# A change to a kernel

A Trainium2 kernel in Tile for eight cores. Each change is traced through the code before it is run; then its result is given, and at the end why.

## The inputs

From the reference program:

~~~python
kernel_name = 'mk_xattn_seq_d1_seqx_r4_68bafb'
~~~

The reference program's inputs, by name, type and shape, before any split over the cores:

~~~text
x: bfloat16 [8, 256, 256]
ctx_1024: bfloat16 [8, 77, 256]
L0_xattn_sa_wq: bfloat16 [256, 256]
L0_xattn_sa_bq: bfloat16 [256]
L0_xattn_sa_wk: bfloat16 [256, 256]
L0_xattn_sa_bk: bfloat16 [256]
L0_xattn_sa_wv: bfloat16 [256, 256]
L0_xattn_sa_bv: bfloat16 [256]
L0_xattn_sa_wo: bfloat16 [256, 256]
L0_xattn_sa_bo: bfloat16 [256]
L0_xattn_ca_wq: bfloat16 [256, 256]
L0_xattn_ca_bq: bfloat16 [256]
L0_xattn_ca_wk: bfloat16 [256, 256]
L0_xattn_ca_bk: bfloat16 [256]
L0_xattn_ca_wv: bfloat16 [256, 256]
L0_xattn_ca_bv: bfloat16 [256]
L0_xattn_ca_wo: bfloat16 [256, 256]
L0_xattn_ca_bo: bfloat16 [256]
L0_xattn_ln1_g: bfloat16 [256]
L0_xattn_ln1_b: bfloat16 [256]
L0_xattn_ln2_g: bfloat16 [256]
L0_xattn_ln2_b: bfloat16 [256]
L0_xattn_ln3_g: bfloat16 [256]
L0_xattn_ln3_b: bfloat16 [256]
L0_xattn_router_w: bfloat16 [256, 8]
L0_xattn_router_b: bfloat16 [8]
L0_xattn_e_w1: bfloat16 [8, 256, 1024]
L0_xattn_e_b1: bfloat16 [8, 1024]
L0_xattn_e_w2: bfloat16 [8, 1024, 256]
L0_xattn_e_b2: bfloat16 [8, 256]
~~~

## The kernel

This version passes the check below.

~~~python
import contextlib
import concourse.bass as bass
from concourse import mybir
F32 = mybir.dt.float32
BF16 = mybir.dt.bfloat16
U32 = mybir.dt.uint32
AF = mybir.ActivationFunctionType
ALU = mybir.AluOpType
P = 128
D = 256
H = 16
HD = 16
S = 256
SE = 77
E = 8
FF = 1024
PRE = "L0_xattn_"
LAG = 4
NF = 6
NY = 4
DIRECT = [0, 2, 2, 1, 1, 1, 1, 1]
WARM = 0.107
PE_SCALE = 0.62
def input_shard_spec():
    c = ("core_a", "core_b", "hbm")
    return {"x": (c, None, None), "ctx_1024": (c, None, None)}
def kernel(tc, ins, outs):
    nc = tc.nc
    W = {k[len(PRE):]: v for k, v in ins.items() if k.startswith(PRE)}
    out = outs[0]
    with contextlib.ExitStack() as es:
        cp = es.enter_context(tc.tile_pool(name="const", bufs=1))
        wp = es.enter_context(tc.tile_pool(name="work", bufs=2))
        ps = es.enter_context(tc.tile_pool(name="ps", bufs=2, space=bass.MemoryType.PSUM))
        def bank(tag, dt=F32):
            return ps.tile([P, 2048 // (4 if dt == F32 else 2)], dt, name=tag, tag=tag, bufs={"st": 4, "b": 3}[tag])
        wz = cp.tile([P, P], BF16, name="wz")
        with tc.high_priority():
            nc.vector.memset(wz[:], 0.0)
        wb = ps.tile([P, 512], F32, name="wb", tag="wb", bufs=1)
        def keep_warm():
            nc.tensor.matmul(wb[:, 0:P], lhsT=wz[:], rhs=wz[:], start=True, stop=True)
        wst, rows, bc = {}, {}, {}
        def load_w(n, eng):
            t = cp.tile([P, 2, D], BF16, name="w_" + n)
            eng.dma_start(out=t[:], in_=W[n][:, :].rearrange("(c p) n -> p c n", p=P))
            wst[n] = t
        def load_row(n, eng, width=D):
            t = cp.tile([1, width], BF16, name="row_" + n)
            eng.dma_start(out=t[:], in_=W[n][:].rearrange("(o d) -> o d", o=1))
            rows[n] = t
        cols = {}
        def load_col(n, eng):
            t = cp.tile([P, 2], BF16, name="col_" + n)
            with nc.allow_non_contiguous_dma(reason="256 elements"):
                eng.dma_start(out=t[:], in_=W[n][:].rearrange("(c p) -> p c", p=P))
            cols[n] = t
        def load_bc(n, eng):
            t = cp.tile([P, D], BF16, name="bc_" + n)
            eng.dma_start(out=t[:], in_=W[n][:].partition_broadcast(P))
            bc[n] = t
        ident = cp.tile([P, P], BF16, name="ident")
        mneg = cp.tile([P, 4, P], BF16, name="mneg")
        with tc.high_priority():
            nc.vector.memset(ident[:], 1.0)
            nc.gpsimd.affine_select(out=ident[:], in_=ident[:], pattern=[[1, P]], compare_op=ALU.is_equal,
                                    fill=0.0, base=0, channel_multiplier=-1)
            nc.vector.memset(mneg[:], 0.0)
            sel = nc.gpsimd.affine_select(out=mneg[:], in_=mneg[:], pattern=[[0, 4], [1, P]], compare_op=ALU.is_ge,
                                          fill=-1e30, base=0, channel_multiplier=-1)
        x_sb = [cp.tile([P, D], BF16, name=f"x{t}") for t in range(2)]
        ctx_sb = cp.tile([SE, D], BF16, name="ctx_sb")
        nc.sync.dma_start(out=x_sb[0][:], in_=ins["x"][0, 0:P, :])
        load_w("sa_wk", nc.scalar)
        load_w("sa_wq", nc.sync)
        load_col("sa_bk", nc.scalar)
        load_col("sa_bq", nc.scalar)
        nc.scalar.preload_act_table_set("natural_log_exp_and_others")
        load_w("sa_wv", nc.sync)
        load_bc("sa_bv", nc.scalar)
        nc.sync.dma_start(out=x_sb[1][:], in_=ins["x"][0, P:S, :])
        load_w("sa_wo", nc.sync)
        load_bc("sa_bo", nc.scalar)
        load_bc("ln1_g", nc.scalar)
        load_bc("ln1_b", nc.scalar)
        load_w("ca_wk", nc.sync)
        load_w("ca_wv", nc.sync)
        load_w("ca_wq", nc.sync)
        load_w("ca_wo", nc.sync)
        with tc.issue_after(sel.ins):
            nc.gpsimd.dma_start(out=ctx_sb[:], in_=ins["ctx_1024"][0])
            load_col("ca_bk", nc.gpsimd)
            load_bc("ca_bv", nc.gpsimd)
            load_col("ca_bq", nc.gpsimd)
            load_bc("ca_bo", nc.gpsimd)
            load_bc("ln2_g", nc.gpsimd)
            load_bc("ln2_b", nc.gpsimd)
            b1r = cp.tile([64, P], BF16, name="b1r")
            nc.gpsimd.dma_start(out=b1r[:], in_=W["e_b1"][:, :].flatten().rearrange("(r p) -> r p", p=P))
        par = cp.tile([P, 2], F32, name="par")
        ones = cp.tile([1, P], BF16, name="ones")
        nc.vector.memset(ones[:], 1.0)
        eps = cp.tile([P, 1], F32, name="eps")
        nc.vector.memset(eps[:], 1e-5)
        onesf = cp.tile([P, P], F32, name="onesf")
        nc.vector.memset(onesf[:], 1.0)
        shift = cp.tile([P, 1], F32, name="shift")
        nc.vector.memset(shift[:], -25.0)
        nhalf = cp.tile([P, 1], F32, name="nhalf")
        nc.vector.memset(nhalf[:], -0.5)
        for q in range(2):
            nc.vector.reduce_sum(out=par[:, q:q + 1], in_=ident[:].rearrange("p (a b j) -> p b a j", b=2, j=HD)[:, q],
                                 axis=mybir.AxisListType.XY)
        parb = cp.tile([P, 2, P], F32, name="parb")
        for q in range(2):
            nc.vector.tensor_copy(out=parb[:, q, :], in_=par[:, q:q + 1].broadcast_to([P, P]))
        iota8 = cp.tile([P, E], F32, name="iota8")
        nc.gpsimd.iota(iota8[:], pattern=[[1, E]], base=0, channel_multiplier=0, allow_small_or_imprecise_dtypes=True)
        rw = cp.tile([P, 2, E], BF16, name="rw")
        eb2 = cp.tile([E, D], BF16, name="eb2")
        def late_loads():
            nc.gpsimd.dma_start(out=rw[:], in_=W["router_w"][:, :].rearrange("(c p) n -> p c n", p=P))
            load_row("router_b", nc.gpsimd, E)
            nc.gpsimd.dma_start(out=eb2[:], in_=W["e_b2"][:, :])
            load_bc("ln3_g", nc.gpsimd)
            load_bc("ln3_b", nc.gpsimd)
        w1, w2 = [], []
        for e in range(E):
            w1.append(cp.tile([P, 2, FF], BF16, name=f"w1_{e}"))
            w2.append(cp.tile([P, 8, D], BF16, name=f"w2_{e}"))
            nc.sync.dma_start(out=w1[e][:], in_=W["e_w1"][e].rearrange("(c p) n -> p c n", p=P))
            nc.sync.dma_start(out=w2[e][:], in_=W["e_w2"][e].rearrange("(c p) n -> p c n", p=P))
        def copy(eng, o, i):
            if eng is nc.scalar:
                nc.scalar.copy(out=o, in_=i)
            else:
                eng.tensor_copy(out=o, in_=i)
        def transpose_to(name, src, n, tag):
            dst = cp.tile([P, 2, n], BF16, name=name)
            pt = bank(tag, BF16)
            for c in range(2):
                nc.tensor.transpose(pt[:, c * P:c * P + n], src[:, c * P:(c + 1) * P], ident[0:n, 0:n])
            nc.vector.tensor_copy(out=dst[:], in_=pt[:, 0:2 * P].rearrange("p (c q) -> p c q", q=P)[:, :, 0:n])
            return dst
        def proj_T(w, n, tag, actT):
            pq = bank(tag)
            for c in range(2):
                for k in range(2):
                    nc.tensor.matmul(pq[:, c * P:c * P + n], lhsT=w[:, k, c * P:(c + 1) * P], rhs=actT[:, k, :],
                                     start=(c == 0 and k == 0), stop=(c == 1 and k == 1))
            return pq[:, 0:2 * P].rearrange("p (c q) -> p c q", q=P)
        def evac_q(name, pq, b):
            r = cp.tile([P, 2, 2, P], BF16, name=name)
            for c in range(2):
                nc.vector.scalar_tensor_tensor(out=r[:, :, c, :], in0=pq[:, c:c + 1, :].broadcast_to([P, 2, P]), scalar=colf[b][:, c:c + 1],
                                               in1=parb[:], op0=ALU.add, op1=ALU.mult)
            return r
        last = [None]
        def normalize(name, o3, sums):
            Osb = cp.tile([P, D], BF16, name=name)
            rs = wp.tile([P, H], F32, name="rs")
            nc.vector.reciprocal(out=rs[:], in_=o3[:, :, HD])
            nc.vector.tensor_tensor(out=Osb[:].rearrange("p (h j) -> p h j", j=HD), in0=o3[:, :, 0:HD],
                                    in1=rs[:].unsqueeze(2).broadcast_to([P, H, HD]), op=ALU.mult)
            if sums is not None:
                nc.vector.tensor_copy(out=sums, in_=o3[:, :, HD])
            return Osb
        def attention_max(name, Q, parts, tag):
            op = bank(tag)
            o3 = op[:, 0:H * (HD + 1)].rearrange("p (h j) -> p h j", j=HD + 1)
            tot = sum(nk for _, _, nk, _ in parts)
            for h in range(H):
                c, i, par_ = h // 8, (h % 8) // 2, h % 2
                st = bank("st")
                off = 0
                for KT, V, nk, masked in parts:
                    if masked:
                        nc.tensor.matmul(st[:, off:off + nk], lhsT=mneg[:, 0, :], rhs=ident[:, 0:nk], start=(off == 0), stop=False)
                    nc.tensor.matmul(st[:, off:off + nk], lhsT=Q[32 * i:32 * i + 32, par_, c, :], rhs=KT[32 * i:32 * i + 32, c, :],
                                     start=(off == 0 and not masked), stop=(off + nk == tot))
                    off += nk
                nm = wp.tile([P, 1], F32, name="nm")
                nc.vector.reduce_max(out=nm[:], in_=st[:, 0:tot], axis=mybir.AxisListType.X)
                nc.vector.tensor_scalar_mul(out=nm[:], in0=nm[:], scalar1=-0.25)
                pe = wp.tile([P, S], BF16, name="pe")
                last[0] = nc.scalar.activation(out=pe[:, 0:tot], in_=st[:, 0:tot], func=AF.Exp, bias=nm[:], scale=0.25)
                off = 0
                pts = []
                for KT, V, nk, masked in parts:
                    pt = bank("st", BF16)
                    nc.tensor.transpose(pt[0:nk, 0:P], pe[:, off:off + nk], ident[:])
                    pT = wp.tile([P, P], BF16, name="pTm", bufs=4)
                    nc.vector.tensor_copy(out=pT[0:nk, :], in_=pt[0:nk, 0:P])
                    pts.append(pT)
                    off += nk
                for j, (KT, V, nk, masked) in enumerate(parts):
                    nc.tensor.matmul(o3[:, h, :], lhsT=pts[j][0:nk, :], rhs=V[0:nk, h, :], start=(j == 0), stop=(j == len(parts) - 1))
            return normalize(name, o3, None)
        def layernorm(src, g, b, dst, on_pool=False):
            st = wp.tile([P, 6], F32, name="st")
            nc.vector.bn_stats(out=st[:], in_=src)
            mv = wp.tile([P, 2], F32, name="mv")
            nc.vector.bn_aggr(out=mv[:], in_=st[:])
            rstd = wp.tile([P, 1], F32, name="rstd")
            if on_pool:
                ve = wp.tile([P, 1], F32, name="ve")
                nc.vector.tensor_scalar_add(out=ve[:], in0=mv[:, 1:2], scalar1=1e-5)
                nc.gpsimd.tensor_tensor(out=rstd[:], in0=ve[:], in1=nhalf[:], op=ALU.pow)
            else:
                lv = wp.tile([P, 1], F32, name="lv")
                nc.scalar.activation(out=lv[:], in_=mv[:, 1:2], func=AF.Ln, bias=eps[:], scale=1.0)
                nc.scalar.activation(out=rstd[:], in_=lv[:], func=AF.Exp, scale=-0.5)
            t_ = wp.tile([P, D], F32, name="lnt")
            nc.vector.scalar_tensor_tensor(out=t_[:], in0=src, scalar=mv[:, 0:1], in1=g[:], op0=ALU.subtract, op1=ALU.mult)
            nc.vector.scalar_tensor_tensor(out=dst, in0=t_[:], scalar=rstd[:], in1=b[:], op0=ALU.mult, op1=ALU.add)
        def out_proj_ln(name, Osb, wo, bo, resid, g, b, tag, on_pool=False):
            OT = transpose_to(name + "_OT", Osb, P, tag)
            po = bank(tag)
            nc.tensor.matmul(po[:, 0:D], lhsT=ident[:], rhs=resid[:], start=True, stop=False)
            nc.tensor.matmul(po[:, 0:D], lhsT=ident[:], rhs=bo[:], start=False, stop=False)
            for c in range(2):
                nc.tensor.matmul(po[:, 0:D], lhsT=OT[:, c, :], rhs=wo[:, c, :], start=False, stop=(c == 1))
            dst = cp.tile([P, D], BF16, name=name)
            layernorm(po[:, 0:D], g, b, dst[:], on_pool)
            return dst
        sums = cp.tile([P, 4, H], F32, name="sums")
        def self_out(t, Osb, n=""):
            return out_proj_ln(f"x1_{t}{n}", Osb, wst["sa_wo"], bc["sa_bo"], x_sb[t], bc["ln1_g"], bc["ln1_b"], "b")
        def cross_q(t, x1, n=""):
            x1T = transpose_to(f"x1T{t}{n}", x1, P, "b")
            return evac_q(f"Qc{t}{n}", proj_T(wst["ca_wq"], P, "b", x1T), "ca_bq")
        def cross_out(t, x1, Ocb, n=""):
            return out_proj_ln(f"x2_{t}{n}", Ocb, wst["ca_wo"], bc["ca_bo"], x1, bc["ln2_g"], bc["ln2_b"], "b", on_pool=(t == 1))
        gd = cp.tile([P, 1], F32, name="gd")
        def load_gelu():
            g = nc.scalar.activation(out=gd[:], in_=eps[:], func=AF.Gelu)
            after_exps(g)
            last[0] = g
        def after_exps(a):
            tc.add_manual_dep(a.ins, last[0].ins.name,
                              mybir.DependencyInfo(mybir.DependencyClass.NoSync, mybir.DependencyReason.DATA),
                              reason="one activation table switch")
        PE, DVE, ACT, POOL = nc.tensor, nc.vector, nc.scalar, nc.gpsimd
        def router_engines(exps):
            return [DVE] * 3 + [ACT] + [DVE] * (3 if exps else 7) + [ACT] + [DVE] * (7 if exps else 6)
        def router_steps(t, x2T, n='', exps=False):
            pl = bank("b")
            nc.tensor.matmul(pl[:, 0:E], lhsT=ones[:], rhs=rows["router_b"][:], start=True, stop=False)
            for c in range(2):
                nc.tensor.matmul(pl[:, 0:E], lhsT=x2T[:, c, :], rhs=rw[:, c, :], start=False, stop=(c == 1))
            yield
            f = {k: wp.tile([P, w], F32, name=k) for k, w in
                 dict(lg=8, m8=8, nm1=1, t8=8, d8=8, e8=8, s8=1, r8=1, fi=2, df=1, te=1, wa=2, c0=E).items()}
            i8 = wp.tile([P, 8], U32, name="i8")
            C = cp.tile([P, E], F32, name=f"C{t}{n}")
            Cb = wp.tile([P, E], BF16, name="Cb")
            wa1, wa2 = f["wa"][:, 0:1], f["wa"][:, 1:2]
            nc.vector.tensor_copy(out=f["lg"][:], in_=pl[:, 0:E])
            yield
            nc.vector.max_with_indices(f["m8"][:], i8[:], f["lg"][:])
            yield
            nc.vector.tensor_scalar_mul(out=f["nm1"][:], in0=f["m8"][:, 0:1], scalar1=-1.0 if exps else -0.5)
            yield
            if exps:
                nc.scalar.activation(out=f["e8"][:], in_=f["m8"][:], func=AF.Exp, bias=f["nm1"][:], accum_out=f["s8"][:])
                yield
            else:
                after_exps(nc.scalar.activation(out=f["t8"][:], in_=f["m8"][:], func=AF.Tanh, bias=f["nm1"][:], scale=0.5))
                yield
                nc.vector.tensor_scalar(out=f["d8"][:], in0=f["t8"][:], scalar1=-1.0, scalar2=1.0, op0=ALU.mult, op1=ALU.add)
                yield
                nc.vector.reciprocal(out=f["d8"][:], in_=f["d8"][:])
                yield
                nc.vector.scalar_tensor_tensor(out=f["e8"][:], in0=f["t8"][:], scalar=1.0, in1=f["d8"][:], op0=ALU.add, op1=ALU.mult)
                yield
                nc.vector.reduce_sum(out=f["s8"][:], in_=f["e8"][:], axis=mybir.AxisListType.X)
                yield
            nc.vector.reciprocal(out=f["r8"][:], in_=f["s8"][:])
            yield
            nc.vector.tensor_copy(out=f["fi"][:], in_=i8[:, 0:2])
            yield
            nc.vector.tensor_scalar(out=f["df"][:], in0=f["e8"][:, 1:2], scalar1=f["e8"][:, 0:1], scalar2=f["r8"][:], op0=ALU.subtract, op1=ALU.mult)
            yield
            if exps:
                nc.scalar.activation(out=f["te"][:], in_=f["df"][:], func=AF.Exp)
                yield
                nc.vector.tensor_scalar_add(out=wa2, in0=f["te"][:], scalar1=1.0)
                yield
                nc.vector.reciprocal(out=wa1, in_=wa2)
                yield
                nc.vector.tensor_mul(out=wa2, in0=f["te"][:], in1=wa1)
                yield
            else:
                after_exps(nc.scalar.activation(out=f["te"][:], in_=f["df"][:], func=AF.Tanh, scale=0.5))
                yield
                nc.vector.tensor_scalar(out=wa1, in0=f["te"][:], scalar1=-0.5, scalar2=0.5, op0=ALU.mult, op1=ALU.add)
                yield
                nc.vector.tensor_scalar(out=wa2, in0=f["te"][:], scalar1=0.5, scalar2=0.5, op0=ALU.mult, op1=ALU.add)
                yield
            nc.vector.tensor_scalar(out=f["c0"][:], in0=iota8[:], scalar1=f["fi"][:, 0:1], scalar2=wa1, op0=ALU.is_equal, op1=ALU.mult)
            yield
            nc.vector.tensor_scalar(out=C[:], in0=iota8[:], scalar1=f["fi"][:, 1:2], scalar2=wa2, op0=ALU.is_equal, op1=ALU.mult)
            yield
            nc.vector.tensor_add(out=C[:], in0=C[:], in1=f["c0"][:])
            yield
            nc.vector.tensor_copy(out=Cb[:], in_=C[:])
            yield C, Cb
        def router(t, x2T, n=""):
            return list(router_steps(t, x2T, n))[-1]
        def acc_steps(t, x2, Cb, n=''):
            pt = bank("b", BF16)
            nc.tensor.transpose(pt[0:E, 0:P], Cb[:], ident[:])
            yield
            CT = cp.tile([E, P], BF16, name=f"CT{t}{n}")
            nc.vector.tensor_copy(out=CT[:], in_=pt[0:E, 0:P])
            yield
            pa = bank("b")
            nc.tensor.matmul(pa[:, 0:D], lhsT=ident[:], rhs=x2[:], start=True, stop=False)
            nc.tensor.matmul(pa[:, 0:D], lhsT=CT[:], rhs=eb2[:], start=False, stop=True)
            yield
            acc = cp.tile([P, D], F32, name=f"acc{t}{n}")
            nc.vector.tensor_copy(out=acc[:], in_=pa[:, 0:D])
            yield acc
        def acc_init(t, x2, Cb, n=''):
            return list(acc_steps(t, x2, Cb, n))[-1]
        def ffn1_steps(e, x2T, direct):
            hT = wp.tile([P, 8, P], BF16, name="hT", bufs=LAG + 3)
            pre = wp.tile([P, 8, P], BF16, name="pre", bufs=LAG + 3) if direct < 2 else None
            def mm(g):
                ph = bank("st")
                for k in range(4):
                    f = 4 * g + k
                    for c in range(2):
                        nc.tensor.matmul(ph[:, k * P:(k + 1) * P], lhsT=w1[e][:, c, f * P:(f + 1) * P],
                                         rhs=x2T[:, c, :], start=(c == 0), stop=(c == 1))
                return ph
            def evac(g, ph):
                if g >= 2 - direct:
                    for k in range(4):
                        f = 4 * g + k
                        after_exps(nc.scalar.activation(out=hT[:, f, :], in_=ph[:, k * P:(k + 1) * P], func=AF.Gelu,
                                                        bias=b1c[:, e * 8 + f:e * 8 + f + 1]))
                else:
                    nc.vector.tensor_tensor(out=pre[:, 4 * g:4 * g + 4, :], in0=ph[:].rearrange("p (k q) -> p k q", q=P),
                                            in1=b1c[:, e * 8 + 4 * g:e * 8 + 4 * g + 4].unsqueeze(2).broadcast_to([P, 4, P]), op=ALU.add)
            def gelu():
                m = 8 - 4 * direct
                if m:
                    after_exps(nc.scalar.activation(out=hT[:, 0:m, :], in_=pre[:, 0:m, :], func=AF.Gelu))
                return hT
            return mm, evac, gelu
        def ffn1(e, x2T, direct):
            mm, evac, gelu = ffn1_steps(e, x2T, direct)
            for g in range(2):
                evac(g, mm(g))
            return gelu()
        def ffn2_steps(e, acc, C, hT):
            py = bank("b")
            for f in range(8):
                nc.tensor.matmul(py[:, 0:D], lhsT=hT[:, f, :], rhs=w2[e][:, f, :], start=(f == 0), stop=(f == 7))
            yield
            if acc is None:
                acc, C = yield
            nc.vector.scalar_tensor_tensor(out=acc[:], in0=py[:, 0:D], scalar=C[:, e:e + 1], in1=acc[:],
                                           op0=ALU.mult, op1=ALU.add)
            yield
        def ffn2(e, acc, C, hT):
            for _ in ffn2_steps(e, acc, C, hT):
                pass
        dve_last = [None]
        tasks = {}
        val = {}
        def task(name, eng, dur, deps, fn, rank, acq=None, n=1, rel=None, at=0.0):
            tasks[name] = dict(eng=eng, dur=dur, deps=deps, fn=fn, rank=rank, acq=acq, n=n, rel=rel, at=at)
        def run_tasks():
            bufs = {"st": 4, "b": 3}
            freed = {k: [] for k in bufs}
            slots = {k: 0 for k in bufs}
            owned, end, free = {}, {}, {}
            todo = list(tasks)
            while todo:
                best = None
                for nm in todo:
                    k = tasks[nm]
                    if any(d not in end for d in k["deps"]):
                        continue
                    st = max([k["at"], free.get(k["eng"], 0.0)]
                             + [end[d] + (0.1 if tasks[d]["eng"] is k["eng"] else 0.2) for d in k["deps"]])
                    if k["acq"]:
                        need = slots[k["acq"]] + k["n"] - bufs[k["acq"]]
                        if any(freed[k["acq"]][i] is None for i in range(max(need, 0))):
                            continue
                        if need > 0:
                            st = max(st, max(freed[k["acq"]][:need]) + 0.15)
                    key = (st + 0.15 * k["rank"], k["rank"], nm)
                    if best is None or key < best[0]:
                        best = (key, nm, st)
                _, nm, st = best
                k = tasks[nm]
                todo.remove(nm)
                if k["acq"]:
                    owned[nm] = (k["acq"], slots[k["acq"]], k["n"])
                    slots[k["acq"]] += k["n"]
                    freed[k["acq"]] += [None] * k["n"]
                if k["eng"] is PE:
                    for _ in range(int((st - free.get(PE, 0.5) - 0.04) / WARM)):
                        keep_warm()
                val[nm] = k["fn"]()
                end[nm] = free[k["eng"]] = st + k["dur"] * (PE_SCALE if k["eng"] is PE else 1.0)
                if k["rel"]:
                    owner, j0, n = k["rel"] if isinstance(k["rel"], tuple) else (k["rel"], 0, None)
                    tag, i, own = owned[owner]
                    for j in range(j0, j0 + (n or own)):
                        freed[tag][i + j] = end[nm]
        def t_transpose(key, name, src, n, tag, rank, deps, at=0.0):
            def pe():
                pt = bank(tag, BF16)
                for c in range(2):
                    nc.tensor.transpose(pt[:, c * P:c * P + n], src()[:, c * P:(c + 1) * P], ident[0:n, 0:n])
                return pt
            def dve():
                dst = cp.tile([P, 2, n], BF16, name=name)
                dve_last[0] = nc.vector.tensor_copy(out=dst[:], in_=val[key + "_pe"][:, 0:2 * P].rearrange("p (c q) -> p c q", q=P)[:, :, 0:n])
                return dst
            task(key + "_pe", PE, 0.21, deps, pe, rank, acq=tag, at=at)
            task(key, DVE, 0.2, [key + "_pe"], dve, rank, rel=key + "_pe")
        colf = {}
        def col32(n):
            def go():
                colf[n] = cp.tile([P, 2], F32, name="colf_" + n)
                nc.vector.tensor_copy(out=colf[n][:], in_=cols[n][:])
            return go
        def t_proj(key, wn, n, tag, rank, xT, evac, dur, deps=[], at=0.0):
            task(key + "_pe", PE, 0.43, [xT], lambda: proj_T(wst[wn], n, tag, val[xT]), rank, acq=tag, at=at)
            task(key, DVE, dur, [key + "_pe"] + deps, lambda: evac(val[key + "_pe"]), rank, rel=key + "_pe")
        def t_kT(name, n, b):
            def go(pq):
                kt = cp.tile([P, 2, n], BF16, name=name)
                nc.vector.tensor_tensor(out=kt[:], in0=pq[:, :, 0:n], in1=cols[b][:].unsqueeze(2).broadcast_to([P, 2, n]), op=ALU.add)
                return kt
            return go
        def t_v(key, name, wn, bn, n, tag, rank, xT, at=0.0, after=[]):
            def pe():
                pv = bank(tag)
                nc.tensor.matmul(pv[0:n, 0:D], lhsT=ident[:, 0:n], rhs=bc[bn][:], start=True, stop=False)
                for c in range(2):
                    nc.tensor.matmul(pv[0:n, 0:D], lhsT=val[xT][:, c, :], rhs=wst[wn][:, c, :], start=False, stop=(c == 1))
                return pv
            def dve():
                v = vt[name]
                nc.vector.tensor_copy(out=v[0:n, :, 0:HD], in_=val[key + "_pe"][0:n, 0:D].rearrange("p (h j) -> p h j", j=HD))
                return v
            task(key + "_pe", PE, 0.64, [xT] + after, pe, rank, acq=tag, at=at)
            task(key, DVE, 0.33, [key + "_pe"], dve, rank, rel=key + "_pe")
        vt = {}
        for name in ("V0", "V1", "Vc"):
            vt[name] = cp.tile([P, H, HD + 1], BF16, name=name)
            nc.vector.memset(vt[name][:, :, HD:HD + 1], 1.0)
        def t_scores(key, qk, kk, nk, rank, banks=None, on_pe=(), on_pool=(), bias=None):
            def pe():
                st = val[banks] if banks else [bank("st") for i in range(4)]
                Q_, KT_ = val[qk], val[kk]
                for c in range(2):
                    for i in range(4):
                        nc.tensor.matmul(st[i][0:nk, c * 2 * P:(c + 1) * 2 * P], lhsT=KT_[32 * i:32 * i + 32, c, :],
                                         rhs=Q_[32 * i:32 * i + 32, :, c, :],
                                         start=i not in on_pe, stop=(c == 1 or i not in on_pe))
                return st
            def exp(i):
                pT = wp.tile([P, 4, P], BF16, name="pT", bufs=20)
                kw = {"bias": bias[0:nk, :]} if bias is not None else {}
                last[0] = nc.scalar.activation(out=pT[0:nk].rearrange("p t q -> p (t q)"), in_=val[key + "_s"][i][0:nk, :],
                                               func=AF.Exp, scale=0.25, **kw)
                return pT
            def mask(i):
                pT = val[f"{key}_e{i}"]
                a = nc.gpsimd.affine_select(out=pT[:], in_=pT[:], pattern=[[0, 4], [1, P]], compare_op=ALU.is_ge,
                                            fill=0.0, base=0, channel_multiplier=-1)
                if key == "s00" and i == on_pool[-1]:
                    with tc.issue_after(a.ins):
                        late_loads()
                return pT
            sk = key + "_s"
            task(sk, PE, 0.45, [qk, kk] + ([banks] if banks else []), pe, rank, acq=None if banks else "st", n=4)
            for i in range(4):
                task(f"{key}_e{i}", ACT, 0.57 if bias is not None else 0.48, [sk] + ([f"{key}_e{i - 1}"] if i else []), lambda i=i: exp(i), rank,
                     rel=(banks or sk, i, 1))
                if i in on_pool:
                    task(f"{key}_m{i}", POOL, 0.58, [f"{key}_e{i}"], lambda i=i: mask(i), rank)
            return [f"{key}_{'m' if i in on_pool else 'e'}{i}" for i in range(4)]
        def t_attn(key, name, parts, sl, tag, rank):
            def pe():
                op = bank(tag)
                o3 = op[:, 0:H * (HD + 1)].rearrange("p (h j) -> p h j", j=HD + 1)
                for i in range(4):
                    for cq in range(4):
                        h = 8 * (cq // 2) + 2 * i + cq % 2
                        for j, (e, v, nk) in enumerate(parts):
                            nc.tensor.matmul(o3[:, h, :], lhsT=val[e[i]][0:nk, cq, :], rhs=val[v][0:nk, h, :],
                                             start=(j == 0), stop=(j == len(parts) - 1))
                return o3
            task(key + "_pv", PE, 0.62 * len(parts), [d for e, v, nk in parts for d in e + [v]], pe, rank, acq=tag)
            task(key, DVE, 0.75, [key + "_pv"], lambda: normalize(name, val[key + "_pv"], sums[:, sl, :]), rank, rel=key + "_pv")
        def t_out(key, name, o, wn, bn, resid, rdep, g, b, tag, rank, on_pool):
            t_transpose(key + "_OT", name + "_OT", lambda: val[o], P, tag, rank, [o])
            def pe0():
                po = bank(tag)
                nc.tensor.matmul(po[:, 0:D], lhsT=ident[:], rhs=resid()[:], start=True, stop=False)
                nc.tensor.matmul(po[:, 0:D], lhsT=ident[:], rhs=bc[bn][:], start=False, stop=False)
                return po
            def pe1():
                for c in range(2):
                    nc.tensor.matmul(val[key + "_po"][:, 0:D], lhsT=val[key + "_OT"][:, c, :], rhs=wst[wn][:, c, :], start=False, stop=(c == 1))
            def stats():
                st = wp.tile([P, 6], F32, name="st")
                nc.vector.bn_stats(out=st[:], in_=val[key + "_po"][:, 0:D])
                mv = wp.tile([P, 2], F32, name="mv")
                nc.vector.bn_aggr(out=mv[:], in_=st[:])
                if on_pool:
                    ve = wp.tile([P, 1], F32, name="ve")
                    nc.vector.tensor_scalar_add(out=ve[:], in0=mv[:, 1:2], scalar1=1e-5)
                    return mv, ve
                return mv, None
            def rstd():
                mv, ve = val[key + "_st"]
                r = wp.tile([P, 1], F32, name="rstd")
                if on_pool:
                    nc.gpsimd.tensor_tensor(out=r[:], in0=ve[:], in1=nhalf[:], op=ALU.pow)
                else:
                    lv = wp.tile([P, 1], F32, name="lv")
                    nc.scalar.activation(out=lv[:], in_=mv[:, 1:2], func=AF.Ln, bias=eps[:], scale=1.0)
                    nc.scalar.activation(out=r[:], in_=lv[:], func=AF.Exp, scale=-0.5)
                return r
            def center():
                t_ = wp.tile([P, D], F32, name="lnt")
                nc.vector.scalar_tensor_tensor(out=t_[:], in0=val[key + "_po"][:, 0:D], scalar=val[key + "_st"][0][:, 0:1], in1=bc[g][:],
                                               op0=ALU.subtract, op1=ALU.mult)
                return t_
            def scale():
                dst = cp.tile([P, D], BF16, name=name)
                nc.vector.scalar_tensor_tensor(out=dst[:], in0=val[key + "_c"][:], scalar=val[key + "_r"][:], in1=bc[b][:], op0=ALU.mult, op1=ALU.add)
                return dst
            task(key + "_po", PE, 0.43, [key + "_OT_pe"] + rdep, pe0, rank, acq=tag)
            task(key + "_wo", PE, 0.43, [key + "_OT", key + "_po"], pe1, rank)
            task(key + "_st", DVE, 0.6, [key + "_wo"], stats, rank)
            task(key + "_r", POOL if on_pool else ACT, 0.5, [key + "_st"], rstd, rank)
            task(key + "_c", DVE, 0.4, [key + "_st"], center, rank, rel=key + "_po")
            task(key, DVE, 0.4, [key + "_c", key + "_r"], scale, rank)
        def t_masks():
            st = [bank("st") for i in range(4)]
            for i in range(2, 4):
                nc.tensor.matmul(st[i][:], lhsT=ident[:], rhs=mneg[:].rearrange("p t q -> p (t q)"), start=True, stop=False)
            return st
        task("sa_bq", DVE, 0.1, [], col32("sa_bq"), 0, at=4.0)
        task("ca_bq", DVE, 0.1, ["V0"], col32("ca_bq"), 0, at=7.0)
        task("m0", PE, 0.85, ["Q0_pe"], t_masks, 0, acq="st", n=4)
        for t in range(2):
            tag = "b"
            xk = f"xT{t}"
            t_transpose(xk, xk, lambda t=t: x_sb[t], P, tag, t, [], at=[2.4, 5.0][t])
            t_proj(f"K{t}", "sa_wk", P, tag, t, xk, t_kT(f"KT{t}", P, "sa_bk"), 0.33, at=3.2)
            t_proj(f"Q{t}", "sa_wq", P, tag, t, xk, lambda pq, t=t: evac_q(f"Q{t}", pq, "sa_bq"), 0.66, deps=["sa_bq"], at=3.8)
            t_v(f"V{t}", f"V{t}", "sa_wv", "sa_bv", P, tag, t, xk, at=4.8, after=["s00_s"] if t == 0 else [])
        t_transpose("cT", "cT", lambda: ctx_sb, SE, "b", 2, ["V1"], at=6.5)
        t_proj("Kc", "ca_wk", SE, "b", 2, "cT", t_kT("KcT", SE, "ca_bk"), 0.23, at=7.0)
        t_v("Vc", "Vc", "ca_wv", "ca_bv", SE, "b", 2, "cT", at=7.5)
        s00 = t_scores("s00", "Q0", "K0", P, 0, banks="m0", on_pe=(2, 3), on_pool=(0, 1))
        s10 = t_scores("s10", "Q1", "K0", P, 1)
        s11 = t_scores("s11", "Q1", "K1", P, 1, on_pool=range(4))
        t_attn("o0", "O0", [(s00, "V0", P)], 0, "b", 0)
        t_attn("o1", "O1", [(s10, "V0", P), (s11, "V1", P)], 1, "b", 1)
        for t in range(2):
            tag = "b"
            t_out(f"x1_{t}", f"x1_{t}", f"o{t}", "sa_wo", "sa_bo", lambda t=t: x_sb[t], [], "ln1_g", "ln1_b", tag, t, False)
            t_transpose(f"x1T{t}", f"x1T{t}", lambda t=t: val[f"x1_{t}"], P, tag, t, [f"x1_{t}"])
            t_proj(f"Qc{t}", "ca_wq", P, tag, t, f"x1T{t}", lambda pq, t=t: evac_q(f"Qc{t}", pq, "ca_bq"), 0.66, deps=["ca_bq"])
            c = t_scores(f"c{t}", f"Qc{t}", "Kc", SE, t, bias=shift)
            t_attn(f"oc{t}", f"Oc{t}", [(c, "Vc", SE)], 2 + t, tag, t)
            t_out(f"x2_{t}", f"x2_{t}", f"oc{t}", "ca_wo", "ca_bo", lambda t=t: val[f"x1_{t}"], [], "ln2_g", "ln2_b", tag, t, t == 1)
            t_transpose(f"x2T{t}", f"x2T{t}", lambda t=t: val[f"x2_{t}"], P, tag, t, [f"x2_{t}"])
        def t_b1c():
            nc.vector.tensor_copy(out=b1c[:], in_=val["b1c_pe"][:, 0:64])
            return b1c
        def t_b1c_pe():
            tb = bank("b", BF16)
            nc.tensor.transpose(tb[:, 0:64], b1r[:], ident[0:64, 0:64])
            return tb
        task("b1c_pe", PE, 0.1, ["Vc"], t_b1c_pe, 2, acq="b", at=12.0)
        task("b1c", DVE, 0.13, ["b1c_pe"], t_b1c, 2, rel="b1c_pe")
        b1c = cp.tile([P, 64], F32, name="b1c")
        task("gelu", ACT, 1.4, [f"c1_e{i}" for i in range(4)], load_gelu, 0)
        def t_router(t, rank, exps):
            gen = []
            def first():
                gen.append(router_steps(t, val[f"x2T{t}"], exps=exps))
                return next(gen[0])
            k = f"R{t}"
            task(k + "_pe", PE, 0.2, [f"x2T{t}"], first, rank, acq="b")
            prev = k + "_pe"
            engs = router_engines(exps)
            for i, eng in enumerate(engs):
                nm = k if i == len(engs) - 1 else f"{k}_{i}"
                task(nm, eng, 0.2 if i == 1 or eng is ACT else 0.1, [prev] + (["gelu"] if eng is ACT and not exps else []), lambda: next(gen[0]),
                     rank, rel=k + "_pe" if i == 0 else None)
                if eng is ACT and exps:
                    tasks["gelu"]["deps"].append(nm)
                prev = nm
        def t_ffn1(e, direct):
            fs = []
            def mm(g):
                if g == 0:
                    fs.extend(ffn1_steps(e, val["x2T0"], direct))
                return fs[0](g)
            k = f"F{e}"
            for g in range(2):
                task(f"{k}_{g}pe", PE, 0.86, ["x2T0"] + ([f"{k}_0pe"] if g else []), lambda g=g: mm(g), 4, acq="st")
                act = g >= 2 - direct
                task(f"{k}_{g}", ACT if act else DVE, 1.0 if act else 0.6, [f"{k}_{g}pe", "b1c"] + (["gelu"] if act else []),
                     lambda g=g: fs[1](g, val[f"{k}_{g}pe"]), 4, rel=f"{k}_{g}pe")
            if direct < 2:
                task(k, ACT, 0.95 - 0.43 * direct, [f"{k}_0", "gelu"] + ([] if direct else [f"{k}_1"]), lambda: fs[2](), 4)
            else:
                task(k, PE, 0.0, [f"{k}_0", f"{k}_1"], lambda: fs[2](), 4)
        def t_acc(t):
            gen = []
            def first():
                gen.append(acc_steps(t, val[f"x2_{t}"], val[f"R{t}"][1]))
                return next(gen[0])
            k = f"A{t}"
            task(k + "_0", PE, 0.1, [f"R{t}"], first, 3, acq="b")
            task(k + "_1", DVE, 0.15, [k + "_0"], lambda: next(gen[0]), 3, rel=k + "_0")
            task(k + "_2", PE, 0.35, [k + "_1"], lambda: next(gen[0]), 3, acq="b")
            task(k, DVE, 0.35, [k + "_2"], lambda: next(gen[0]), 3, rel=k + "_2")
        def t_ffn2(e):
            gen = []
            def first():
                gen.append(ffn2_steps(e, None, None, val[f"F{e}"]))
                return next(gen[0])
            def second():
                next(gen[0])
                return gen[0].send((val["A0"], val["R0"][0]))
            k = f"Y{e}"
            task(k + "_pe", PE, 1.69, [f"F{e}", "A0"], first, 3, acq="b")
            task(k, DVE, 0.4, [k + "_pe", "A0"] + ([f"Y{e - 1}"] if e else []), second, 3, rel=k + "_pe")
        t_router(0, 1, True)
        t_router(1, 3, False)
        t_acc(0)
        for e in range(NY):
            t_ffn2(e)
        for e in range(NF):
            t_ffn1(e, DIRECT[e])
        with tc.manual_schedule(engines={mybir.EngineType.PE, mybir.EngineType.DVE, mybir.EngineType.Activation}):
            run_tasks()
        Q, KT, V = [val["Q0"], val["Q1"]], [val["K0"], val["K1"]], [val["V0"], val["V1"]]
        kc, vc = val["Kc"], val["Vc"]
        x2_0, x2_1, x2T0, x2T1 = (val[k] for k in ("x2_0", "x2_1", "x2T0", "x2T1"))
        R0, R1 = val["R0"], val["R1"]
        def check_sums():
            s64 = sums[:].rearrange("p a h -> p (a h)")
            ok1 = cp.tile([P, 4 * H], F32, name="ok1")
            nc.vector.tensor_scalar(out=ok1[:], in0=s64, scalar1=1e-30, scalar2=None, op0=ALU.is_ge)
            ok2 = cp.tile([P, 4 * H], F32, name="ok2")
            nc.vector.scalar_tensor_tensor(out=ok2[:], in0=s64, scalar=1e28, in1=ok1[:], op0=ALU.is_le, op1=ALU.mult)
            okp = cp.tile([P, 1], F32, name="okp")
            nc.vector.reduce_sum(out=okp[:], in_=ok2[:], axis=mybir.AxisListType.X)
            okt = bank("b")
            nc.tensor.matmul(okt[:, 0:1], lhsT=onesf[:], rhs=okp[:], start=True, stop=True)
            fl = cp.tile([P, 8], F32, name="fl")
            nc.vector.tensor_scalar(out=fl[:], in0=okt[:, 0:1].broadcast_to([P, 8]), scalar1=float(P * 4 * H), scalar2=None, op0=ALU.is_equal)
            fla = cp.tile([P, 8, 8], F32, name="fla")
            with tc.collective(replica_groups=[list(range(8))], shared_outs=[fla[:]], sems=1) as cc:
                (recv,) = cc.sems
                cc.remote_dma_broadcast_einops(fla[:], fl[:], remote_sem=recv, repeat="R p f -> S p R f")
                cc.wait_inc(recv, 16, acquire=[fla[:]])
            fls = cp.tile([1, 1], F32, name="fls")
            nc.vector.reduce_sum(out=fls[:], in_=fla[0:1, :, 0], axis=mybir.AxisListType.X)
            fli = cp.tile([1, 1], mybir.dt.int32, name="fli")
            nc.vector.tensor_copy(out=fli[:], in_=fls[:])
            return fli
        def finish(t, acc, n=""):
            mine = cp.tile([P, D], BF16, name=f"mine{t}{n}")
            layernorm(acc[:], bc["ln3_g"], bc["ln3_b"], mine[:], on_pool=True)
            every = cp.tile([P, 8, D], BF16, name=f"every{t}{n}")
            with tc.collective(replica_groups=[list(range(8))], shared_outs=[every[:]], sems=1) as cc:
                (recv,) = cc.sems
                cc.remote_dma_broadcast_einops(every[:], mine[:], remote_sem=recv, repeat="R p f -> S p R f")
                cc.wait_inc(recv, 16, acquire=[every[:]])
            nc.sync.dma_start(out=out[:, t * P:(t + 1) * P, :].rearrange("r p d -> p r d"), in_=every[:])
        def moe(x2, x2T, R, n="", hook=None, done=(), acc0=(None, None), ny=0):
            items = [(e, t) for t in range(2) for e in range(E)]
            acc = list(acc0)
            hs = dict(done)
            for k in range(len(items) + LAG):
                if hook:
                    hook(k)
                if k < len(items) and k not in hs:
                    e, t = items[k]
                    hs[k] = ffn1(e, x2T[t], 1 if k < 6 else 0)
                j = k - LAG
                if j >= ny:
                    e, t = items[j]
                    if acc[t] is None:
                        acc[t] = acc_init(t, x2[t], R[t][1], n)
                    ffn2(e, acc[t], R[t][0], hs.pop(j))
                    if e == E - 1:
                        finish(t, acc[t], n)
        flag = {}
        def hook(k):
            if k == 7:
                with tc.issue_after(dve_last[0].ins):
                    flag["i"] = check_sums()
            if k == 2 * E:
                flag["v"] = nc.values_load(flag["i"][0:1, 0:1], min_val=0, max_val=8)
        moe([x2_0, x2_1], [x2T0, x2T1], [R0, R1], hook=hook, done={e: val[f"F{e}"] for e in range(NF)}, acc0=(val["A0"], None), ny=NY)
        with tc.If(flag["v"] < 8, preferred_fallthrough_block=False):
            x2s, x2Ts, Rs = [], [], []
            for t in range(2):
                b_ = "b"
                o = attention_max(f"O{t}f", Q[t], [(KT[u], V[u], P, u == t) for u in range(t + 1)], b_)
                x1 = self_out(t, o, "f")
                o = attention_max(f"Oc{t}f", cross_q(t, x1, "f"), [(kc, vc, SE, False)], b_)
                x2s.append(cross_out(t, x1, o, "f"))
                x2Ts.append(transpose_to(f"x2T{t}f", x2s[t], P, b_))
            load_gelu()
            moe(x2s, x2Ts, [router(t, x2Ts[t], "f") for t in range(2)], "f")
~~~

## The check

Each version is built for the chip and then run in the instruction-level simulator with its race detector on. The run must end, and the outputs must be finite and agree with the reference within bounds. A version can fail by a data race, a semaphore race, a deadlock, NaN or inf, wrong values, a read of memory that it has not written, or a refusal by the build. The simulator fills memory that was never written with NaN and refuses most reads of bytes that still belong to an earlier tile. Tile gives a tile its slot at its first write; tiles of one tag take their slots in the order in which the code first writes them, while other ready work may be reordered; a deadlock over slots is found when the kernel is built.

## Change 1, to the kernel above

~~~diff
--- before.py
+++ after.py
@@ -605,7 +605,7 @@
                 if eng is ACT and exps:
                     tasks["gelu"]["deps"].append(nm)
                 prev = nm
-        def t_ffn1(e, direct):
+        def t_ffn1(e, direct, rank):
             fs = []
             def mm(g):
                 if g == 0:
@@ -616,7 +616,7 @@
                 task(f"{k}_{g}pe", PE, 0.86, ["x2T0"] + ([f"{k}_0pe"] if g else []), lambda g=g: mm(g), 4, acq="st")
                 act = g >= 2 - direct
                 task(f"{k}_{g}", ACT if act else DVE, 1.0 if act else 0.6, [f"{k}_{g}pe", "b1c"] + (["gelu"] if act else []),
-                     lambda g=g: fs[1](g, val[f"{k}_{g}pe"]), 4, rel=f"{k}_{g}pe")
+                     lambda g=g: fs[1](g, val[f"{k}_{g}pe"]), rank, rel=f"{k}_{g}pe")
             if direct < 2:
                 task(k, ACT, 0.95 - 0.43 * direct, [f"{k}_0", "gelu"] + ([] if direct else [f"{k}_1"]), lambda: fs[2](), 4)
             else:
@@ -642,13 +642,13 @@
             k = f"Y{e}"
             task(k + "_pe", PE, 1.69, [f"F{e}", "A0"], first, 3, acq="b")
             task(k, DVE, 0.4, [k + "_pe", "A0"] + ([f"Y{e - 1}"] if e else []), second, 3, rel=k + "_pe")
-        t_router(0, 1, True)
+        t_router(0, 2, True)
         t_router(1, 3, False)
         t_acc(0)
         for e in range(NY):
             t_ffn2(e)
         for e in range(NF):
-            t_ffn1(e, DIRECT[e])
+            t_ffn1(e, DIRECT[e], 1 if e == 0 else 4)
         with tc.manual_schedule(engines={mybir.EngineType.PE, mybir.EngineType.DVE, mybir.EngineType.Activation}):
             run_tasks()
         Q, KT, V = [val["Q0"], val["Q1"]], [val["K0"], val["K1"]], [val["V0"], val["V1"]]
~~~

### Trace

1. The diff, in order.
   - Hunk 1: `def t_ffn1(e, direct, rank)` gains a third parameter. No buffer is touched.
   - Hunk 2: the evacuation tasks `F{e}_0` and `F{e}_1` take `rank` in place of 4. They read a "st" bank and `b1c`, write `pre` or `hT`, and release the bank. The matmul tasks and the closing `F{e}` task keep rank 4.
   - Hunk 3: `t_router(0, 2, True)` replaces rank 1, so `R0_pe` ("b" bank) and every `R0` step move to rank 2. The call to `t_ffn1` passes 1 for expert 0 and 4 for experts 1 to 5.

2. Names and arity. The only `t_ffn1` call passes three arguments. `rank` is a plain argument of `task`, evaluated when the task is declared; the lambdas capture only `g`, `fs` and `val`. Nothing new is read.

3. What rank can do. In `run_tasks`, rank enters only `key = (st + 0.15 * k["rank"], k["rank"], nm)`. A task is considered only when all `deps` are in `end`, and only when `freed[k["acq"]][i]` is set for the slots it needs. So the change can permute emission among ready tasks but cannot put a reader before its producer. Every altered task depends on `x2T0`: `R0_pe` directly, `F0_g` through `F0_gpe`. Emission up to `x2T0` is therefore identical to before.

4. Could the "st" pool close a cycle? `F1_0pe` (DIRECT 2) holds a bank until `F1_0`, which needs "gelu"; "gelu" needs `c1_e0..3`; these need `c1_s`, which takes n=4, thus all four banks. If `F1_0pe` were emitted before `c1_s`, no candidate would remain and `_, nm, st = best` would fail. Rough times from the durations: `s00` exps end near 8, `s10` near 10.6, `s11` near 13; `c0_s` follows near 14.4 and `c1_s` near 20. The chain of t=0 still runs four exps of 0.57, the weighted sum, normalize 0.75, projection, statistics and two 0.4 steps, putting `x2T0` near 21.4. So `c1_s` is emitted before `x2T0`, in the untouched part, and FFN matmuls then queue behind its four banks.

5. Correction in care to step 4: those times are estimates with a margin of about 1.4. Should `c1_s` fall later, `F1_0pe` still has rank 4, and it must follow `F0_0pe` and `F0_1pe` in PE time; the new rank of `F0_0` could delay a t=1 DVE step by 0.6. That leaves a small residue, not a shown failure.

6. After `c1_s`, does "gelu" remain reachable? It needs the two ACT steps of `R0`, which use only PE, DVE, ACT and one "b" bank. `F0_0` and `F0_1` are both DVE (direct 0: `g >= 2` is false) and need `b1c`, whose chain starts from `Vc`. Neither waits for "gelu". Blocked FFN tasks are simply not candidates until earlier banks have been marked freed.

7. "b" pool, three banks. `R0_pe` is released by `R0_0`, the first DVE copy. A po bank is released by `_c`, a transpose by its copy, `Y{e}_pe` by `Y{e}`, whose `A0` is already a dependency of `Y{e}_pe`. No holder needs a further "b" bank before its release, so delaying `R0` by one rank closes no loop.

8. Work tiles. Router scratch has bufs=2 for `R0` and `R1`: both fit. `hT` has 7 slots for 6 experts here, `pre` 7 slots for 4 (experts 0, 3, 4, 5). Layernorm scratch belongs to two serial chains, at most two live. New order of first writes overflows none.

9. Activation order. Does any Exp land behind the Gelu load? `tasks["gelu"]["deps"].append(nm)` still adds both Exp steps of `R0`, and `F0` still lists "gelu". `x2_1_r` runs on POOL. A function missing from the active set would, per the Trainium skill's ScalarE page, give wrong results silently, but the back end places a load before each activation that needs one, so order is only a cost here.

10. Numerics. Each `Y{e}` depends on `Y{e-1}`, so the accumulation order stays. FFN operands are unchanged. `dve_last` is the last transpose copy emitted, `x2T1`'s, as t=1 trails. The count of `keep_warm` matmuls may alter, into `wb`, which nobody reads.

11. Weighing: the riskiest effect is the bank order of step 4, closed by the `freed[...] is None` test together with `c1_s` preceding `x2T0`. No fault was reached; a pass is forecast, with a residual chance of a build-time deadlock.

Verdict before the run: it passes the check (chance of passing: 92 in 100).

### Result

The version read memory that it had not written, or went out of bounds.

~~~text
concourse.bass_interp.WorkerFailure: Worker process crashed during simulation: 1 (exit code 1), 2 (exit code 1), 3 (exit code 1), 4 (exit code 1), 5 (exit code 1), 6 (exit code 1), 7 (exit code 1), 8 (exit code 1)
Worker 1 raised RuntimeError: Attempt to read data for sbuf tensor hT_918 (id: 175) accessed memory that's uninitialized
(The other workers' errors are in this exception's `raised`, and on stderr.)
~~~

## Trying a fix

The message names an SBUF tile of name `hT`, number 918, read in worker 1 where nothing had been written. With `direct` 1, `F3_1` writes `hT[:, 4:8]` by four Gelus and the closing task `F3` only `hT[:, 0:4]`; `F3` lists `F3_0` and "gelu", not `F3_1`. `Y3_pe` reads all eight slices but waits only for `F3` and `A0`. So `run_tasks` may emit it before `F3_1`, and Tile cannot order a read after a later write. The rank arguments 1 for `F0` and 2 for `R0` shift the keys; likely that lets `Y3_pe` overtake. Experts 0 to 2 join both halves; 4 and 5 are read after `run_tasks`. The repair must order `Y{e}_pe` after `F{e}_1`. Placed at the reader, it leaves the dependencies of `F3` alone.

~~~diff
--- before.py
+++ after.py
@@ -641,5 +641,5 @@
                 return gen[0].send((val["A0"], val["R0"][0]))
             k = f"Y{e}"
-            task(k + "_pe", PE, 1.69, [f"F{e}", "A0"], first, 3, acq="b")
+            task(k + "_pe", PE, 1.69, [f"F{e}", f"F{e}_1", "A0"], first, 3, acq="b")
             task(k, DVE, 0.4, [k + "_pe", "A0"] + ([f"Y{e - 1}"] if e else []), second, 3, rel=k + "_pe")
         t_router(0, 2, True)
~~~

All four `Y{e}_pe` tasks have an `F{e}_1` to name, since `NY` is 4 and `NF` is 6. With it emitted first, each of the eight slices has its writer before the matmuls. No tile is added. `F3_1` needs no result of `Y3`, so no cycle arises; `Y3_pe` merely takes its "b" bank later. The new emission order might still expose another fault, which seems unlikely. Chance of passing: 93 in 100.

The patched version passed the check.

The run confirms that ordering `Y{e}_pe` after `F{e}_1` is enough for this check; it does not print the failing emission order, and the patched version was not run on a chip. The patch cures the fault and keeps all the new ranks. The dependency list of `F{e}` could be mended instead; it stays incomplete for experts 4 and 5, which have no Y task in `run_tasks`.

## Why change 1 failed

An operand whose reader is emitted before its writer is read as it lies: under the manual schedule the emission order is the program order, and Tile orders a read only after writes that precede it. Before the change only the order that `run_tasks` happened to choose protected the second half of the tile. By the order of change 1 a chip would multiply stale SBUF bytes into the result, so it is harmed too (not run).

The trace in hindsight. Step 3 went wrong: the change "cannot put a reader before its producer". That assumed the `deps` lists are complete; step 3 never compared them with what each `fn` reads. Step 10's "FFN operands are unchanged" falls with it.

Step 5 is also false in saying `F1_0pe` must follow `F0_1pe`: no dependency links them, and `F0_1pe` pays the same-engine 0.1 after `F0_0pe`, so with banks free `F1_0pe` has the smaller key. That rule pushes second halves back, the very shape of the fault.

Step 7 is false in saying that no holder needs a further "b" bank before its release: `Y{e}` depends on `Y{e-1}`, whose `Y{e-1}_pe` takes a bank of its own, and nothing in `deps` puts `Y{e-1}_pe` before `Y{e}_pe`. That gap did not cause this failure, since the build finished. Step 2's list of captures also leaves out `k`, which is harmless because `k` is fixed within each call.

Step 8 counted `hT` slots (6 of 7) correctly but not which halves were written. The deadlock of steps 4 and 5 was not what was reported.

To carry over. When a change alters priorities in a scheduler whose emission order is held only by hand-written dependency lists, compare each consumer's list with every task that writes the tile it reads, per mode such as direct=1; a missing entry may have been covered only by the old order.
